# A change to a kernel

A Trainium2 kernel in raw Bass. Each change is traced through the code before it is run; then its result is given, and at the end why.

## The inputs

From the reference program:

~~~python
kernel_name = 'mk_xattn_ffn_d4_seqx_r8_7de162'
~~~

The reference program's inputs, by name, type and shape:

~~~text
x: float32 [16, 64, 256]
ctx_2048: float32 [16, 64, 256]
L0_xattn_w: float32 [256]
L0_xattn_u: float32 [256]
L0_ffn_W_gate: float32 [16, 256]
L0_ffn_W_qkv: float32 [768, 256]
L1_xattn_wq: float32 [256, 256]
L1_xattn_bq: float32 [256]
L1_xattn_wkv: float32 [512, 256]
L1_xattn_bkv: float32 [512]
L1_xattn_wp: float32 [256, 256]
L1_xattn_bp: float32 [256]
L1_ffn_input2: float32 [256, 256]
L1_ffn_scale: float32 []
L1_ffn_scale1: float32 []
L2_ffn_w_gate_up: float32 [2048, 256]
L2_ffn_w_proj: float32 [256, 1024]
L3_ffn_gate_w: float32 [8, 256]
L3_ffn_w1: float32 [8, 896, 256]
L3_ffn_w2: float32 [8, 256, 896]
L3_ffn_w3: float32 [8, 896, 256]
~~~

## The kernel

This version passes the check below. Parts that the changes do not touch are left out, as marked.

~~~python
from contextlib import ExitStack
import concourse.bass as bass
from concourse import mybir
F32 = mybir.dt.float32
BF16 = mybir.dt.bfloat16
I32 = mybir.dt.int32
U32 = mybir.dt.uint32
ALU = mybir.AluOpType
ACT = mybir.ActivationFunctionType
AX = mybir.AxisListType
P = 128
B, T, D = 16, 64, 256
N = B * T
NT = N // P
KC = D // P
H = 16
HD = D // H
HC = P // HD
NEG = -1e38
MASKED = -1e30
MAGIC = 1.5 * 2.0 ** 23
DH = 8
UNITS = N // DH
TU = P // DH
RING = 4
BEHIND = 12
F8_MAX = 448.0
F32_EPS = 2.0 ** -23
H6 = 4 * D
GROUP = 64
E8, I8 = 8, 896
ESIZE = 3 * I8 * D // P
SLOTS = (2 * N + E8 * (P - 1)) // P
STAGES = 8
class Chain:
    def __init__(self, eng, sem):
        self.eng, self.sem, self.n = eng, sem, 0
    def link(self, ins):
# ... lines 39 to 45 stand in the diff
        def sb(name, shape, dt=F32):
            return ctx.enter_context(nc.sbuf_tensor(name, shape, dt))
        def sem(name):
            return ctx.enter_context(nc.semaphore(name))
        class Signals(dict):
            def __init__(self, stage):
                self.stage = stage
            def __missing__(self, name):
                self[name] = sem(self.stage + name)
                return self[name]
        X = sb("X", [P, NT * D])
        XN = sb("XN", [P, NT * D])
        ident = sb("ident", [P, P])
        identb = sb("identb", [P, P], BF16)
        stats = sb("stats", [P, NT * 6])
        meanvar = sb("meanvar", [P, NT * 2])
        vareps = sb("vareps", [P, NT])
        rstd = sb("rstd", [P, NT])
        half_neg = sb("half_neg", [P, NT])
        WORDS = 8 * 21 * 256
        region = sb("region", [P, WORDS])
        top = [WORDS]
        def carve(*shape, dt=F32):
            n = 1
            for s in shape:
                n *= s
            words = n if dt in (F32, I32, U32) else (n + 1) // 2
            top[0] -= words
            assert top[0] >= 0, "the shared region is full"
            ap = region[:, top[0]:top[0] + words]
            if dt != F32:
                ap = ap.bitcast(dt)
            if len(shape) == 2:
                ap = ap.rearrange("p (a b) -> p a b", a=shape[0])
            if len(shape) == 3:
                ap = ap.rearrange("p (a b c) -> p a b c", a=shape[0], b=shape[1])
            if len(shape) == 4:
                ap = ap.rearrange("p (a b c d) -> p a b c d", a=shape[0], b=shape[1], c=shape[2])
            return ap
        bank = [ctx.enter_context(nc.psum_tensor(f"bank{i}", [P, 1024], F32)) for i in range(4)]
        def ps(b, lo=0, hi=512):
            return bank[b // 2][:, 512 * (b % 2) + lo:512 * (b % 2) + hi]
        C = carve(NT * D)
        CT = carve(KC, N)
        XT = carve(KC, N)
        wqkvT = carve(KC, 3 * D)
        wgT = carve(KC, H)
        wkvT = carve(KC, 2 * D)
        wqT = carve(KC, D)
        wpT = carve(KC, D)
        ucol, wcol, nucol, nwcol, bqcol, bkcol = (carve(KC) for _ in range(6))
# ... lines 97 to 107 stand in the diff
        s_ln = sem("norm_chain")
        s_var = sem("variance_ready")
        s_rstd = sem("rstd_ready")
        s_xn = sem("norm_ready")
        s_dve = sem("vector_chain")
        s_act = sem("scalar_chain")
        s_pool = sem("gpsimd_chain")
# ... lines 115 to 121 stand in the diff
        s_wps, s_wt = sem("weights_in_psum"), sem("weights_ready")
        s_dq = sem("weights_dequantised")
        mark = top[0]
        DEC, O, G, A, E, A2, E2, EV2, PS_, QS_, EV, DEN, NUM = ([carve(N + 4) for _ in range(KC)] for _ in range(13))
        wqs = carve(4, 4)
        top[0] = after_raw
        QT = carve(KC, N)
        KT = carve(KC, N)
        V = carve(NT, D)
        SEL = carve(NT, 2 * HD)
        OA = carve(NT, D)
        KBD = [[carve(HC, P) for _ in range(KC)] for _ in range(2)]
        VBD = [carve(2, 8, 2 * (HD + 1)) for _ in range(2)]
        SS = [carve(H * T) for _ in range(2)]
        PR = [carve(H * T) for _ in range(2)]
        PT = carve(H * T)
        tmp = carve(2 * D)
        nmx = carve(H)
        rec = carve(H)
        gate = carve(8, H)
        krep = carve(HC, HD)
        kTs = carve(P)
        headmask = carve(HC)
        revh = carve(H)
        causal = carve(HC, T, dt=BF16)
        causal_f = carve(T)
        at = Signals("a_")
        wide = sb("wide", [P, 22 * D])
        top[0] = WORDS - 2 * NT * D
        KS = [carve(TU, D, dt=BF16) for _ in range(RING)]
        QS = [carve(TU, D, dt=BF16) for _ in range(RING)]
        VT1 = carve(KC, UNITS + 1, 2 * DH)
        cpart = [carve(N * D // P, dt=BF16) for j in range(3)]
# ... lines 155 to 222 left out
        before = small(P // 2).bitcast(BF16)
# ... lines 224 to 245 left out
        def vec_norm(e, ch, s):
            if s:
                e.wait_ge(x_done, NT * s)
            else:
                e.wait_ge(ld["x"], 16)
# ... lines 251 to 255 left out
            ch.link(last)
            e.tensor_scalar(vareps[:, :], meanvar[:, 1:2 * NT:2], 1e-5, None, ALU.add).then_inc(s_var, 1)
            e.wait_ge(s_rstd, s + 1)
            for i in range(NT):
                e.tensor_scalar(XN[:, D * i:D * i + D], X[:, D * i:D * i + D], meanvar[:, 2 * i:2 * i + 1],
                                rstd[:, i:i + 1], ALU.subtract, ALU.mult).then_inc(s_xn, 1)
        def pool_norm(e, s):
            e.wait_ge(s_var, s + 1)
            e.tensor_tensor(rstd[:, :], vareps[:, :], half_neg[:, :], ALU.pow).then_inc(s_rstd, 1)
        def quantise(e, ch, src, dst, sc):
            ch.link(e.tensor_reduce(sc[:, 0:1], src, AX.X, ALU.max, apply_absolute_value=True))
            ch.link(e.tensor_scalar(sc[:, 1:2], sc[:, 0:1], 1.0 / 127.0, 1e-8, ALU.mult, ALU.max))
            ch.link(e.reciprocal(sc[:, 2:3], sc[:, 1:2]))
            ch.link(e.tensor_scalar(dst, src, sc[:, 2:3], 127.0, ALU.mult, ALU.min))
            ch.link(e.tensor_scalar(dst, dst, -127.0, MAGIC, ALU.max, ALU.add))
            return e.tensor_scalar(dst, dst, MAGIC, sc[:, 1:2], ALU.subtract, ALU.mult)
        def round_f8(e, ch, v, m, out_):
            ch.link(e.tensor_scalar(m.bitcast(U32), v.bitcast(U32), 0x7F800000, None, ALU.bitwise_and))
            ch.link(e.tensor_scalar(m, m, 2.0 ** -6, 1.5 * 2.0 ** 20, ALU.max, ALU.mult))
            ch.link(e.tensor_tensor(v, v, m, ALU.add))
            ch.link(e.tensor_tensor(v, v, m, ALU.subtract))
            ch.link(e.tensor_scalar(m, v, F8_MAX, -F8_MAX, ALU.min, ALU.max))
            ch.link(e.tensor_tensor(m, v, m, ALU.subtract))
            ch.link(e.tensor_scalar(m, m, 3e38, 0.0, ALU.mult, ALU.mult))
            return e.tensor_tensor(out_, v, m, ALU.add)
        def split3(e, ch, src, rest, parts):
            ch.link(e.tensor_copy(parts[0], src))
            ch.link(e.tensor_tensor(rest, src, parts[0], ALU.subtract))
            ch.link(e.tensor_copy(parts[1], rest))
            ch.link(e.tensor_tensor(rest, rest, parts[1], ALU.subtract))
            return e.tensor_copy(parts[2], rest)
        def w_blocks():
            def flat(dst, raw, rows):
# ... lines 289 to 296 stand in the diff
                if i >= 2:
                    e.wait_ge(a["s"], NT * s + i - 1)
                for c in range(1 if s == 0 else KC):
                    src = kTs if s == 0 else KT[:, c, P * i:P * i + P]
                    last = e.tensor_tensor(KBD[i % 2][c], src.unsqueeze(1).broadcast_to([P, HC, P]),
                                           headmask.unsqueeze(2).broadcast_to([P, HC, P]), ALU.mult)
                last.then_inc(a["kbd"], 1)
            if s == 0:
                for t in range(NT + 1):
                    if t >= 1:
                        e.wait_ge(a["kt"], t)
                        kbd(t - 1)
                    if t < NT:
                        e.wait_ge(a["sel"], t + 1)
                        if t >= 1:
                            e.wait_ge(a["ktps"], t)
                        e.tensor_copy(krep, SEL[:, t, 0:HD].unsqueeze(1).broadcast_to([P, HC, HD])).then_inc(a["krep"], 1)
            else:
                for i in range(NT):
                    e.wait_ge(a["k"], KC * (1 + i // 4))
                    kbd(i)
# ... lines 318 to 324 stand in the diff
                    f, hf = g % KC, g // KC
                    for c in range(KC):
                        last = e.matmul(ps(first + g), w[:, c, lo + P * f:lo + P * f + P], src[:, c, 512 * hf:512 * hf + 512],
                                        start=(c == 0), stop=(c == KC - 1))
                    last.then_inc(done, 1)
            e.wait_ge(s_turned, TURN[f"att{s}"] + 4)
            if s == 0:
# ... lines 332 to 337 stand in the diff
                    for c in range(KC):
                        last = e.matmul(ps(4 + i // 2, D * (i % 2), D * (i % 2) + D), CT[:, c, P * i:P * i + P],
                                        wkvT[:, c, D:2 * D], start=(c == 0), stop=(c == KC - 1))
                    last.then_inc(a["vps"], 1)
            def key_value(i):
                if i >= 2:
                    e.wait_ge(a["sel"], i - 1)
                    e.wait_ge(a["kt"], i - 1)
                if i >= 4:
                    e.wait_ge(a["o"], NT * s + i - 3)
                if i == 0:
                    e.wait_ge(a["q"], 4 * s + 4)
                for c in range(KC):
                    e.matmul(ps(4 + i % 2, 288, 288 + H), XT[:, c, P * i:P * i + P], wgT[:, c, :],
                             start=(c == 0), stop=(c == KC - 1))
                for c in range(KC):
                    last = e.matmul(ps(6 + i % 2), XT[:, c, P * i:P * i + P], wqkvT[:, c, D:3 * D],
                                    start=(c == 0), stop=(c == KC - 1))
                last.then_inc(a["kv"], 1)
            def key_T(i):
                e.wait_ge(a["krep"], i + 1)
                if i >= 4:
                    e.wait_ge(a["o"], NT * s + i - 3)
                e.transpose(ps(4 + i % 2, 320, 320 + P), krep.rearrange("p a b -> p (a b)"), ident[:, :]).then_inc(a["ktps"], 1)
            def sbank(i):
                return bank[0 if s == 0 or i % 2 == 0 else 3]
            def scores(i):
                e.wait_ge(a["kbd"], NT * s + i + 1)
                if s == 0:
                    if i >= 1:
                        e.wait_ge(a["ss"], NT * s + i)
                else:
                    if i == 0:
# ... lines 371 to 418 left out
            if s == 1:
                e.wait_ge(a["on"], NT)
                token_to_channel(XN, 0)
                e.wait_ge(s_turned, TURN["att1out"] + 4)
                for i in range(NT):
                    for c in range(KC):
                        last = e.matmul(ps(4 + i // 2, D * (i % 2), D * (i % 2) + D), XT[:, c, P * i:P * i + P],
                                        wpT[:, c, :], start=(c == 0), stop=(c == KC - 1))
                    last.then_inc(a["prj"], 1)
        def act_attention(e, ch, s, leave, turned):
            a = at
            turned(XT, 0, f"att{s}")
# ... lines 431 to 485 left out
            if s == 1:
                turned(XT, 0, "att1out")
        def vec_attention(e, ch, s):
# ... lines 489 to 497 left out
            def select(i):
                lg = ps(4 + i % 2, 288, 288 + H)
# ... lines 500 to 512 left out
                ind = gate[:, 2, :].unsqueeze(2).broadcast_to([P, H, HD])
# ... lines 514 to 520 left out
                ch.link(e.tensor_reduce(SEL[:, i, :].rearrange("p (s d) -> p s d", d=HD),
                                        tmp.rearrange("p (s h d) -> p s d h", h=H, d=HD), AX.X, ALU.add))
                e.tensor_scalar(SEL[:, i, HD:2 * HD], SEL[:, i, HD:2 * HD], gate[:, 5, 2:3], None, ALU.mult).then_inc(a["sel"], 1)
            def shift(i):
# ... lines 525 to 531 left out
                e.tensor_tensor(SS[i % 2].rearrange("p (h m) -> p h m", m=T), src,
                                gate[:, 6, :].unsqueeze(2).broadcast_to([P, H, T]), ALU.subtract).then_inc(a["ss"], 1)
# ... lines 534 to 538 left out
            def normalise(i):
                e.wait_ge(a["pv"], NT * s + i + 1)
                o = ps(4 + i % 2, 0, H * (HD + 1)).rearrange("p (h d) -> p h d", d=HD + 1)
                ch.link(e.reciprocal(rec.unsqueeze(2), o[:, :, HD:HD + 1]))
                dst = OA[:, i, :]
                ins = e.tensor_tensor(dst.rearrange("p (h d) -> p h d", d=HD), o[:, :, 0:HD],
                                      rec.unsqueeze(2).broadcast_to([P, H, HD]), ALU.mult)
# ... lines 546 to 569 left out
        def vec_f8(e, ch):
            e.wait_ge(f["ld"], 48)
# ... lines 572 to 634 left out
        def sp_channel(e):
            for half in range(2):
                sp_parts(e, c_dram, cpart, g5["cpart"], g5["cst"], half)
            e.wait_ge(g5["cst"], 16 * 3 * NT)
            e.wait_ge(g5["blank"], 1)
            for r in range(RING):
                e.dma_start(KS[r][ROWS:ROWS + 3, :, :], fill5[32:35, :].rearrange("p (u d) -> p u d", d=D))\
                    .then_inc(g5["kone"], 16)
            for i in range(RING):
                sp_stack_k(e, i)
            sp_parts(e, q_dram, qpart, g5["qpart"], g5["qst0"], 0)
            e.wait_ge(g5["qst0"], 16 * 5 * NT // 2)
            for i in range(NT // 2):
                sp_stack_q(e, i)
            sp_parts(e, q_dram, qpart, g5["qpart"], g5["qst1"], 1)
            e.wait_ge(g5["qst1"], 16 * 5 * NT // 2)
            for i in range(NT):
                if i + RING < NT:
                    sp_stack_k(e, i + RING)
                    sp_stack_q(e, i + RING)
                values_in(e, i)
        def maxima_in(e, i):
            e.wait_ge(g5[f"nst{i % 2}"], 16 * (i // 2 + 1))
            e.dma_start(QS[i % RING][ROWS:ROWS + 3, :, :].rearrange("j u d -> j (u d)"),
                        n_dram[i].rearrange("(j r) m -> j (r m)", j=3)).then_inc(g5[f"nm{i % 2}"], 16)
        def act_values_out(e, i):
            e.wait_ge(g5["o"], 4 * (i + 1))
            e.dma_start(o_dram[i].rearrange("q p d -> p q d"), OALL[i % 2]).then_inc(g5[f"ost{i % 2}"], 16)
        def values_in(e, i):
            e.wait_ge(g5[f"ost{i % 2}"], 16 * (i // 2 + 1))
            if i >= 2:
                e.wait_ge(x_done, 4 * NT + i - 1)
            v = o_dram[i].rearrange("q (g r) d -> (q g) r d", g=4)
# ... lines 668 to 673 stand in the diff
                cols = slice(half * h_, half * h_ + half)
                ch.link(split3(e, ch, C[:, cols], crest[:, cols], [c[:, cols] for c in cpart]))
                e.sem_inc(g5["cpart"], 1)
            for r in range(RING):
                for a in (KS[r], QS[r]):
                    ch.link(e.memset(a[64:P, :, :].rearrange("p u d -> p (u d)").bitcast(U32), 0))
            ch.link(e.memset(fill5[0:32, :], 0.0))
            ch.link(e.memset(fill5[32:64, :], 1.0))
            e.sem_inc(g5["blank"], 1)
            ch.link(e.memset(VT1, 1.0))
            ch.link(e.tensor_copy(VT1[:, :, 0:UNITS, 0:DH], CT.rearrange("p c (u k) -> p c u k", k=DH)))
            e.sem_inc(g5["vt"], 1)
        def pair_steps(fns):
            for w in range(PAIRS + max(lag for _, lag in fns) + 1):
                for fn, lag in fns:
                    if 0 <= w - lag < PAIRS:
                        fn(w - lag)
        def pe_channel(e):
            e.wait_ge(x_done, 4 * NT)
            e.wait_ge(g5["kone"], 16 * RING)
            e.wait_ge(g5["vt"], 1)
            def scores(w):
                i = w // TP5
                if w % TP5 == 0:
                    e.wait_ge(g5[f"ks{i % RING}"], 48 * (i // RING + 1))
                    e.wait_ge(g5[f"qs{i % RING}"], 64 * (i // RING + 1))
                for u in range(2):
                    n = 2 * w + u
                    if n >= 2:
                        e.wait_ge(g5["max"], n - 1)
                    for mc in range(KC):
                        last = e.matmul(ps(u, D * mc, D * mc + D), QS[i % RING][:, n % TU, P * mc:P * mc + P],
                                        KS[i % RING][:, n % TU, :], start=True, stop=True)
# ... lines 707 to 728 left out
            def values(w):
# ... lines 730 to 732 left out
                for nc_ in range(KC):
                    for u in range(2):
                        g = 2 * (w % 2) + u
                        n = 2 * w + u
                        flat = VT1[:, nc_, :, :].rearrange("p u k -> p (u k)")
                        last = e.matmul(ps(6, 0, D)[32 * g:32 * g + 32, :], flat[:, 2 * DH * n:2 * DH * n + 32],
# ... lines 739 to 806 left out
        def sp_ternary(e):
            e.wait_ge(x_done, 5 * NT)
            e.dma_start(tg_raw, L2_ffn_w_gate_up.rearrange("(r p) d -> p r d", p=P)).then_inc(g6["ld"], 16)
            e.dma_start(tp_raw, L2_ffn_w_proj.rearrange("(r p) d -> p r d", p=P)).then_inc(g6["ld"], 16)
        def vec_ternary_weights(e, ch):
            e.wait_ge(g6["ld"], 32)
            both = ((tg_raw.rearrange("p a b -> p (a b)"), tg.rearrange("p a b -> p (a b)"), 0),
                    (tp_raw.rearrange("p a b -> p (a b)"), tp.rearrange("p a b -> p (a b)"), 2 * H6 // P * D))
            for raw, w, lo in both:
# ... lines 816 to 832 left out
                e.tensor_tensor(w, w, pos, ALU.add).then_inc(g6["tern"], 1)
# ... lines 834 to 840 left out
        def vec_ternary(e, ch):
            vec_norm(e, ch, 5)
            vec_ternary_weights(e, ch)
            flat = [a.rearrange("p a b -> p (a b)") for a in x6]
            e.wait_ge(s_turned, TURN["tern"] + 4)
            split3(e, ch, XT6.rearrange("p a b -> p (a b)"), x6rest.rearrange("p a b -> p (a b)"), flat).then_inc(g6["x3"], 1)
# ... lines 847 to 878 left out
        def act_ternary(e, ch, turned):
            turned(XT6, 0, "tern")
            for g, (dst, _) in enumerate(t6_blocks()):
# ... lines 882 to 900 left out
        def pe_ternary(e, token_to_channel):
            e.wait_ge(s_xn, 6 * NT)
            token_to_channel(XN, 0)
            for g, (_, blocks) in enumerate(t6_blocks()):
                e.wait_ge(g6["tern"], 1 if g < 4 else 2)
                if g >= 4:
                    e.wait_ge(g6["w"], g - 3)
                for j, b in enumerate(blocks):
                    last = e.transpose(ps(g % 4 + 4).bitcast(BF16)[:, P * j:P * j + P], b, identb[:, :])
                last.then_inc(g6["wps"], 1)
            e.wait_ge(g6["w"], 6)
            e.wait_ge(g6["x3"], 1)
            def gate_up(i):
                for hf in range(2):
                    if i >= 1:
                        e.wait_ge(g6["h"], 2 * i + hf - 1)
                    for j in range(3):
                        for c in range(KC):
                            for gu in range(2):
                                lo = H6 * gu + 512 * hf
                                last = e.matmul(bank[hf][:, 512 * gu:512 * gu + 512], x6[j][:, c, P * i:P * i + P],
                                                guT[:, c, lo:lo + 512], start=(j == 0 and c == 0), stop=(j == 2 and c == KC - 1))
                    last.then_inc(g6["gu"], 1)
            def hidden_T(i):
                e.wait_ge(g6["h"], 2 * i + 2)
                if i >= 1:
                    e.wait_ge(g6["htA"], i)
                    e.wait_ge(g6["htD"], i)
                for k in range(H6 // P):
                    last = e.transpose(bank[2][:, P * k:P * k + P], H6B[i % 2][:, P * k:P * k + P], ident[:, :])
                last.then_inc(g6["tps"], 1)
            def project(i):
                e.wait_ge(g6["htA"], i + 1)
                e.wait_ge(g6["htD"], i + 1)
                if i >= 2:
                    e.wait_ge(x_done, 5 * NT + i - 1)
                for k in range(H6 // P):
                    last = e.matmul(ps(6 + i % 2, 0, D), HT6[i % 2][:, P * k:P * k + P], wpjT[:, k, :], start=(k == 0),
                                    stop=(k == H6 // P - 1))
# ... lines 940 to 945 stand in the diff
                    e.wait_ge(g7["p"], i - 1)
                for b in range(2):
                    rows = slice(T * b, T * b + T)
                    for ec in range(KC):
                        last = e.matmul(bank[i % 2][:, 512 * b + D * ec:512 * b + D * ec + D],
                                        C[rows, D * i + P * ec:D * i + P * ec + P], XN[rows, D * i:D * i + D],
                                        start=True, stop=True)
                last.then_inc(g7["s"], 1)
            def values(i):
                e.wait_ge(g7["vt"], i + 1)
                if i >= 2:
                    e.wait_ge(x_done, 6 * NT + i - 1)
                for b in range(2):
                    for ec in range(KC):
                        last = e.matmul(ps(4 + i % 2, 0, D)[T * b:T * b + T, :], VT7[i % 2][:, 2 * b + ec, :],
                                        PR7[i % 2][:, 2 * b + ec, :], start=(ec == 0), stop=(ec == KC - 1))
                last.then_inc(g7["o"], 1)
            tile_steps([(scores, 0), (values, 1)])
        def act_batch(e):
            for i in range(NT):
                e.wait_ge(g7["max"], i + 1)
                if i >= 2:
                    e.wait_ge(g7["o"], i - 1)
                    e.wait_ge(g7["vt"], i - 1)
                for j in range(4):
                    last = e.activation(PR7[i % 2][:, j, :], bank[i % 2][:, D * j:D * j + D], ACT.Exp,
                                        bias=nmax7[:, i % 2, j:j + 1], scale=D ** -0.5, accum_out=sum7[:, i % 2, j:j + 1])
                last.then_inc(g7["p"], 1)
        def vec_batch(e, ch):
            vec_norm(e, ch, 6)
            def maxima(i):
                e.wait_ge(g7["s"], i + 1)
                if i >= 2:
# ... lines 979 to 982 left out
            def weigh(i):
# ... lines 984 to 987 left out
                for b in range(2):
                    for ec in range(KC):
                        j = 2 * b + ec
                        last = e.tensor_scalar(VT7[i % 2][:, j, :], CT[:, ec, P * i + T * b:P * i + T * b + T],
# ... lines 992 to 1001 left out
        def sp_experts(e):
            e.wait_ge(x_done, 6 * NT)
            e.dma_start(gwT, L3_ffn_gate_w).then_inc(g8["gld"], 16)
# ... lines 1005 to 1063 left out
        def vec_experts(e, ch):
# ... lines 1065 to 1107 left out
            for k, o in enumerate(("o1", "o2")):
# ... lines 1109 to 1141 left out
        def act_experts(e, turned):
            turned(XT8, 0, "moe")
# ... lines 1144 to 1164 left out
        def pe_experts(e, token_to_channel):
            e.wait_ge(s_xn, 8 * NT)
            token_to_channel(XN, 0)
            e.wait_ge(s_turned, TURN["moe"] + 4)
# ... lines 1169 to 1189 left out
                off = expert(s)
                e.wait_ge(g8["xbT"], s + 1)
                hw = I8 // 2
                for hf in range(2):
                    if later(s, 1):
                        e.wait_ge(g8["h"], 2 * s + hf - 1)
                    for c in range(KC):
                        for gu in range(2):
                            last = e.matmul(bank[hf][:, 512 * gu:512 * gu + hw], xbT[par][:, P * c:P * c + P],
                                            region[:, bass.ds(off + (2 * gu + c) * I8 + hw * hf, hw)],
                                            start=(c == 0), stop=(c == KC - 1))
                    last.then_inc(g8["gu"], 1)
            def hidden_T(s, par):
                e.wait_ge(g8["h"], 2 * s + 2)
                if later(s, 1):
                    e.wait_ge(g8["htA"], s)
                    e.wait_ge(g8["htD"], s)
                for k in range(I8 // P):
                    last = e.transpose(bank[2][:, P * k:P * k + P], HB8[par][:, P * k:P * k + P], ident[:, :])
                last.then_inc(g8["tps"], 1)
            def down(s, par):
                off = expert(s)
                e.wait_ge(g8["htA"], s + 1)
                e.wait_ge(g8["htD"], s + 1)
                if later(s, 1):
                    e.wait_ge(g8["y"], s)
                for k in range(I8 // P):
                    last = e.matmul(ps(7, 0, D), HT8[par][:, P * k:P * k + P],
                                    region[:, bass.ds(off + 4 * I8 + D * k, D)], start=(k == 0), stop=(k == I8 // P - 1))
                last.then_inc(g8["out"], 1)
            slot_steps(e, [(rows_T, 0), (down, 3), (hidden_T, 2), (gate_up, 1)])
        block = ctx.enter_context(nc.Block())
        @block.sync
# ... lines 1223 to 1239 stand in the diff
                e.dma_start(fsc[:, 0:1], L1_ffn_scale.unsqueeze(0).partition_broadcast(P)).then_inc(f["ld"], 16)
                e.dma_start(fsc[:, 1:2], L1_ffn_scale1.unsqueeze(0).partition_broadcast(P)).then_inc(f["ld"], 16)
            if STAGES > 4:
                sp_channel(e)
            if STAGES > 5:
                sp_ternary(e)
            if STAGES > 7:
                sp_experts(e)
            e.wait_ge(x_done, NT * (STAGES - 1 + 1))
            e.dma_start(out.rearrange("(t b) s d -> (b s) t d", b=2),
                        X[:, :].rearrange("p (t d) -> p t d", d=D)).then_inc(s_out, 16)
            e.wait_ge(s_out, 16)
        @block.gpsimd
        def _(e):
            ch = Chain(e, s_pool)
            e.memset(half_neg[:, :], -0.5)
            ch.link(e.memset(ident[:, :], 0.0))
            ch.link(e.affine_select(out=ident[:, :], in_=ident[:, :], compare_op=ALU.not_equal, fill=1.0, base=0,
                                    pattern=[[-1, P]], channel_multiplier=1))
            e.tensor_copy(identb[:, :], ident[:, :]).then_inc(s_ident, 1)
            e.wait_ge(ld["cols"], 96)
            ch.link(e.tensor_scalar(nucol, ucol, -1.0, None, ALU.mult))
            ch.link(e.tensor_scalar(nwcol, wcol, -1.0, None, ALU.mult))
            for c in range(KC):
# ... lines 1264 to 1269 stand in the diff
                e.wait_ge(s_scan, c + 1)
                ch.link(e.tensor_tensor(DEN[c][:, 0:N], A[c][:, 0:N], QS_[c][:, 0:N], ALU.mult))
                e.tensor_tensor(DEN[c][:, 0:N], DEN[c][:, 0:N], E[c][:, 0:N], ALU.add).then_inc(s_den, 1)
            e.wait_ge(x_done, 1 * NT)
            ch.link(e.memset(headmask, 1.0))
            ch.link(e.affine_select(out=headmask, in_=headmask, compare_op=ALU.is_ge, fill=0.0, base=0,
                                    pattern=[[-HD, HC]], channel_multiplier=1))
            ch.link(e.affine_select(out=headmask, in_=headmask, compare_op=ALU.is_ge, fill=0.0, base=HD - 1,
                                    pattern=[[HD, HC]], channel_multiplier=-1))
            ch.link(e.iota(revh, [[-1, H]], base=H, channel_multiplier=0, allow_small_or_imprecise_dtypes=True))
            ch.link(e.memset(causal_f, 0.0))
            for b in range(2):
                ch.link(e.affine_select(out=causal_f[T * b:T * b + T, :], in_=causal_f[T * b:T * b + T, :],
                                        compare_op=ALU.is_ge, fill=MASKED, base=0, pattern=[[-1, T]],
                                        channel_multiplier=1))
            ch.link(e.tensor_copy(causal, causal_f.unsqueeze(1).broadcast_to([P, HC, T])))
            for v in VBD:
                ch.link(e.memset(v, 0.0))
            for v in VBD:
                for h2 in range(2):
                    e.memset(v[T * h2:T * h2 + T, :, :, (HD + 1) * h2 + HD:(HD + 1) * h2 + HD + 1], 1.0)\
                        .then_inc(at["consts"], 1)
            e.wait_ge(at["consts"], 4)
            for s in (0, 1):
                if STAGES > s + 1:
                    pool_norm(e, s + 1)
                    pool_attention(e, ch, s)
            if STAGES > 3:
                pool_norm(e, 3)
            if STAGES > 4:
                pool_channel(e, ch)
                pool_norm(e, 4)
                for i in range(NT):
                    maxima_in(e, i)
            if STAGES > 5:
                pool_ternary(e)
            if STAGES == 7:
                pool_norm(e, 6)
            if STAGES > 7:
                pool_experts(e, ch)
        @block.tensor
        def _(e):
            e.wait_ge(s_ident, 1)
            def token_to_channel(src, first):
                for g in range(2 * KC):
                    c, hf = g % KC, g // KC
                    for j in range(4):
                        i = 4 * hf + j
# ... lines 1318 to 1339 stand in the diff
                    last = e.transpose(ps(g % 4, at_, at_ + n), srcb, ident[0:n, 0:n])
                    at_ += n
                last.then_inc(s_wps, 1)
            for c in range(KC):
                e.wait_ge(s_yt, c + 1)
                if c == 0:
                    e.wait_ge(s_turned, TURN["wkv"] + 4)
                for hf in range(2):
                    for j in range(4):
                        i = 4 * hf + j
                        last = e.transpose(ps(4 + 2 * c + hf, P * j, P * j + P), NUM[c][:, P * i:P * i + P], ident[:, :])
                    last.then_inc(s_yps, 1)
            for s in (0, 1):
                if STAGES > s + 1:
                    pe_attention(e, s, token_to_channel)
            if STAGES > 3:
                pe_f8(e)
            if STAGES > 4:
                pe_channel(e)
            if STAGES > 5:
                pe_ternary(e, token_to_channel)
            if STAGES > 6:
                pe_batch(e)
            if STAGES > 7:
                pe_experts(e, token_to_channel)
        @block.scalar
        def _(e):
            ch = Chain(e, s_act)
            def turned(dst, first, what):
                leave(dst, first, s_turn, s_turned, base=TURN[what])
            def leave(dst, first, full, done, bias=None, base=0):
                for g in range(2 * KC):
                    c, hf = g % KC, g // KC
                    e.wait_ge(full, base + g + 1)
                    d = dst[:, c, 512 * hf:512 * hf + 512]
                    if bias is None:
# ... lines 1376 to 1382 stand in the diff
                g = G[c][:, 0:N]
                for (p, sp, bp), (q, sq, bq_), done in (((A2[c], 1.0, nwcol), (E2[c], -1.0, wcol), s_e2),
                                                        ((A[c], 1.0, ucol), (E[c], -1.0, nucol), s_e1)):
                    e.activation(p[:, 0:N], g, ACT.Relu, bias=bp[:, c:c + 1], scale=sp)
                    ch.link(e.activation(q[:, 0:N], g, ACT.Relu, bias=bq_[:, c:c + 1], scale=sq))
                    e.activation(p[:, 0:N], p[:, 0:N], ACT.Exp, scale=-1.0)
                    e.activation(q[:, 0:N], q[:, 0:N], ACT.Exp, scale=-1.0).then_inc(done, 1)
            for g, (dst, srcs) in enumerate(w_blocks()):
                e.wait_ge(s_wps, g + 1)
                n = dst.shape[1]
                e.activation(dst, ps(g % 4, 0, n), ACT.Copy).then_inc(s_wt, 1)
            for s in (0, 1):
                if STAGES > s + 1:
                    act_attention(e, ch, s, leave, turned)
            if STAGES > 3:
                act_f8(e)
            if STAGES > 4:
                act_channel(e)
            if STAGES > 5:
                act_ternary(e, ch, turned)
            if STAGES > 6:
                act_batch(e)
            if STAGES > 7:
                act_experts(e, turned)
        @block.vector
        def _(e):
            ch = Chain(e, s_dve)
            for c in range(KC):
                e.memset(O[c][:, 0:1], 0.0)
                e.memset(PS_[c][:, 0:1], 0.0)
                e.memset(QS_[c][:, 0:1], 0.0)
            vec_norm(e, ch, 0)
            s_dq_count = [1, 2, 3, 4]
            e.wait_ge(ld["wqp"], 32)
            for w in (wq_raw, wp_raw):
                for r in range(KC):
                    quantise(e, ch, w[:, r, :], w[:, r, :], wqs[:, 0, :]).then_inc(s_dq, 1)
                    e.wait_ge(s_dq, s_dq_count.pop(0))
            e.wait_ge(s_turned, TURN["wkv"] + 4)
            e.wait_ge(s_dec, KC)
            for c in range(KC):
# ... lines 1424 to 1430 stand in the diff
                e.tensor_tensor_scan(QS_[c][:, 1:N + 1], A2[c][:, 0:N], E2[c][:, 0:N], 0.0, ALU.mult, ALU.add).then_inc(s_scan, 1)
                ch.link(e.tensor_tensor_scan(PS_[c][:, 1:N + 1], A2[c][:, 0:N], EV2[c][:, 0:N], 0.0, ALU.mult, ALU.add))
                e.wait_ge(s_e1, c + 1)
                ch.link(e.tensor_tensor(NUM[c][:, 0:N], A[c][:, 0:N], PS_[c][:, 0:N], ALU.mult))
                e.wait_ge(s_den, c + 1)
                e.tensor_tensor(NUM[c][:, 0:N], NUM[c][:, 0:N], EV[c][:, 0:N], ALU.add)
                ch.link(e.reciprocal(DEN[c][:, 0:N], DEN[c][:, 0:N]))
                e.tensor_tensor(NUM[c][:, 0:N], NUM[c][:, 0:N], DEN[c][:, 0:N], ALU.mult).then_inc(s_yt, 1)
            Xv = X[:, :].rearrange("p (t d) -> p t d", d=D)
            for c in range(KC):
                for hf in range(2):
                    e.wait_ge(s_yps, 2 * c + hf + 1)
                    xs = Xv[:, 4 * hf:4 * hf + 4, P * c:P * c + P]
                    e.tensor_tensor(xs, xs, ps(4 + 2 * c + hf).rearrange("p (t d) -> p t d", d=P), ALU.add).then_inc(x_done, 2)
            for s in (0, 1):
                if STAGES > s + 1:
                    vec_attention(e, ch, s)
            if STAGES > 3:
                vec_f8(e, ch)
            if STAGES > 4:
                vec_channel(e, ch)
            if STAGES > 5:
                vec_ternary(e, ch)
            if STAGES > 6:
# ... lines 1455 to 1461 stand in the diff
    n = w.ndim
    w = w.reshape(*w.shape[:-1], w.shape[-1] // P, P)
    return w.transpose(*range(n - 2), n, n - 1, n - 2)
def kernel(**inputs):
    import numpy as _np
    import concourse.bacc as _bacc
    from concourse import mybir as _mybir
# ... lines 1469 to 1475 stand in the diff
    for name in _INS:
        a = _np.ascontiguousarray(inputs[name])
        arrays[f"in_{name}_dram"] = a
        args.append(nc.dram_tensor(f"in_{name}_dram", a.shape, _mybir.dt.from_np(a.dtype), kind="ExternalInput").ap())
    args.append(nc.dram_tensor("out_0_dram", (B, T, D), _mybir.dt.float32, kind="ExternalOutput").ap())
    program(nc, *args)
    r = _run(nc, [arrays], core_ids=[0])
    return r.results[0]["out_0_dram"]
~~~

## The check

Each version is built for the chip and then run in the instruction-level simulator with its race detector on. The run must end, and the outputs must be finite and agree with the reference within bounds. A version can fail by a data race, a semaphore race, a deadlock, NaN or inf, wrong values, a read of memory that it has not written, or a refusal by the build. The simulator fills memory that was never written with NaN and refuses most reads of bytes that still belong to an earlier tile.

## Change 1, to the kernel above

~~~diff
--- before.py
+++ after.py
@@ -39,7 +39,7 @@
         self.n = self.n + 1
         ins.then_inc(self.sem, 1)
         self.eng.wait_ge(self.sem, self.n)
-def program(nc, x, ctx_2048, L0_xattn_w, L0_xattn_u, L0_ffn_W_gate, L0_ffn_W_qkv, L1_xattn_wq, L1_xattn_bq,
+def program(nc, x, ctx_2048, ctx_channels, L0_xattn_w, L0_xattn_u, L0_ffn_W_gate, L0_ffn_W_qkv, L1_xattn_wq, L1_xattn_bq,
             L1_xattn_wkv, L1_xattn_bkv, L1_xattn_wp, L1_xattn_bp, L1_ffn_input2, L1_ffn_scale, L1_ffn_scale1,
             L2_ffn_w_gate_up, L2_ffn_w_proj, L3_ffn_gate_w, L3_ffn_experts, out):
     with ExitStack() as ctx:
@@ -97,11 +97,8 @@
         bvrow = carve(D)
         bprow = carve(D)
         after_weights = top[0]
-        wqkv_raw = carve(3 * KC, D)
-        wkv_raw = carve(2 * KC, D)
         wq_raw = carve(KC, D)
         wp_raw = carve(KC, D)
-        wg_raw = carve(D)
         after_raw = top[0]
         s_ident = sem("ident_ready")
         ld = Signals("loaded_")
@@ -115,7 +112,7 @@
         x_done = sem("residual_tiles_done")
         s_out = sem("out_stored")
         s_turn, s_turned = sem("turned_in_psum"), sem("turned_ready")
-        TURN = {n: 2 * KC * j for j, n in enumerate(("ctx", "wkv", "att0", "att1", "att1out", "tern", "moe"))}
+        TURN = {n: 2 * KC * j for j, n in enumerate(("wkv", "att0", "att1", "att1out", "tern", "moe"))}
         s_dec, s_g, s_e2, s_e1 = sem("decay_ready"), sem("gap_ready"), sem("state_factors"), sem("out_factors")
         s_scan, s_den, s_yt = sem("q_scanned"), sem("denominator_ready"), sem("wkv_ready")
         s_yps = sem("wkv_in_psum")
@@ -289,8 +286,7 @@
                 blocks = [raw[:, r, P * c:P * c + P] for c in range(KC) for r in range(rows)]
                 d = dst.rearrange("p a b -> p (a b)")
                 return [(d[:, 512 * g:512 * g + 512], blocks[4 * g:4 * g + 4]) for g in range(len(blocks) // 4)]
-            g = [(wgT.rearrange("p a b -> p (a b)"), [wg_raw[0:H, P * c:P * c + P] for c in range(KC)])]
-            return g + flat(wqkvT, wqkv_raw, 6) + flat(wkvT, wkv_raw, 4) + flat(wqT, wq_raw, 2) + flat(wpT, wp_raw, 2)
+            return flat(wqT, wq_raw, 2) + flat(wpT, wp_raw, 2)
         def pool_attention(e, ch, s):
             a = at
             def kbd(i):
@@ -318,7 +314,7 @@
         def pe_attention(e, s, token_to_channel):
             a = at
             e.wait_ge(s_xn, NT * (s + 2)) if s == 0 else e.wait_ge(a["oq"], NT)
-            e.wait_ge(s_wt, 1 + 3 + 2 + 1 + 1)
+            e.wait_ge(ld["wqkv"], 32) if s == 0 else e.wait_ge(s_wt, 2)
             token_to_channel(XN, 0)
             def project_T(w, lo, src, first, done):
                 for g in range(2 * KC):
@@ -332,6 +328,8 @@
                 project_T(wqkvT, 0, XT, 4, a["qps"])
             else:
                 project_T(wqT, 0, XT, 4, a["qps"])
+                e.wait_ge(ld["ctxT"], 16)
+                e.wait_ge(ld["wkv"], 16)
                 project_T(wkvT, 0, CT, 0, a["kps"])
                 e.wait_ge(a["q"], 4 * s + 4)
                 for i in range(NT):
@@ -668,6 +666,7 @@
             for dst, lo in ((NUM5, 0), (DEN5, DH)):
                 e.dma_start(dst[i % 2], v[:, lo:lo + DH, :])                    .then_inc(g5[f"oin{i % 2}"], 16)
         def pool_channel(e, ch):
+            e.wait_ge(ld["ctx"], 16)
             e.wait_ge(x_done, 3 * NT)
             half = N * D // P // 2
             for h_ in range(2):
@@ -940,6 +939,7 @@
                 last.then_inc(g6["prj"], 1)
             tile_steps([(gate_up, 0), (hidden_T, 1), (project, 2)])
         def pe_batch(e):
+            e.wait_ge(ld["ctx"], 16)
             e.wait_ge(s_xn, 7 * NT)
             def scores(i):
                 if i >= 2:
@@ -1223,17 +1223,18 @@
         def _(e):
             e.dma_start(X[:, :].rearrange("p (t d) -> p t d", d=D),
                         x.rearrange("(t b) s d -> (b s) t d", b=2)).then_inc(ld["x"], 16)
-            e.dma_start(C.rearrange("p (t d) -> p t d", d=D),
-                        ctx_2048.rearrange("(t b) s d -> (b s) t d", b=2)).then_inc(ld["ctx"], 16)
             for dst, src in ((ucol, L0_xattn_u), (wcol, L0_xattn_w), (bqcol, L1_xattn_bq), (bkcol, L1_xattn_bkv[0:D])):
                 e.dma_start(dst, src.rearrange("(c p) -> p c", p=P), allow_slow_non_contiguous=True).then_inc(ld["cols"], 16)
             for dst, src in ((bvrow, L1_xattn_bkv[D:2 * D]), (bprow, L1_xattn_bp)):
                 e.dma_start(dst, src.partition_broadcast(P)).then_inc(ld["cols"], 16)
             e.dma_start(wq_raw, L1_xattn_wq.rearrange("(r p) d -> p r d", p=P)).then_inc(ld["wqp"], 16)
             e.dma_start(wp_raw, L1_xattn_wp.rearrange("(r p) d -> p r d", p=P)).then_inc(ld["wqp"], 16)
-            e.dma_start(wqkv_raw, L0_ffn_W_qkv.rearrange("(r p) d -> p r d", p=P)).then_inc(ld["wqkv"], 16)
-            e.dma_start(wg_raw[0:H, :], L0_ffn_W_gate).then_inc(ld["wqkv"], 16)
-            e.dma_start(wkv_raw, L1_xattn_wkv.rearrange("(r p) d -> p r d", p=P)).then_inc(ld["wkv"], 16)
+            e.dma_start(CT, ctx_channels).then_inc(ld["ctxT"], 16)
+            e.dma_start(wqkvT, L0_ffn_W_qkv).then_inc(ld["wqkv"], 16)
+            e.dma_start(wgT, L0_ffn_W_gate).then_inc(ld["wqkv"], 16)
+            e.dma_start(wkvT, L1_xattn_wkv).then_inc(ld["wkv"], 16)
+            e.dma_start(C.rearrange("p (t d) -> p t d", d=D),
+                        ctx_2048.rearrange("(t b) s d -> (b s) t d", b=2)).then_inc(ld["ctx"], 16)
             if STAGES > 3:
                 e.wait_ge(x_done, 3 * NT)
                 e.dma_start(q2_raw, L1_ffn_input2.rearrange("(c p) d -> p c d", p=P)).then_inc(f["ld"], 16)
@@ -1264,6 +1265,7 @@
                 ch.link(e.tensor_copy(DEC[c][:, 0:N], wcol[:, c:c + 1].broadcast_to([P, N])))
                 e.memset(DEC[c][:, 0:N:T], NEG).then_inc(s_dec, 1)
             pool_norm(e, 0)
+            e.wait_ge(ld["ctxT"], 16)
             for c in range(KC):
                 e.wait_ge(s_e1, c + 1)
                 ch.link(e.tensor_tensor(EV[c][:, 0:N], E[c][:, 0:N], CT[:, c, :], ALU.mult))
@@ -1318,22 +1320,12 @@
                         last = e.transpose(ps(first + g, P * j, P * j + P), src[:, D * i + P * c:D * i + P * c + P],
                                            ident[:, :])
                     last.then_inc(s_turn, 1)
-            e.wait_ge(ld["ctx"], 16)
-            token_to_channel(C, 0)
             e.wait_ge(s_xn, NT)
             token_to_channel(XN, 4)
             blocks = w_blocks()
             for g, (_, srcs) in enumerate(blocks):
                 if g == 0:
-                    e.wait_ge(ld["wqkv"], 32)
-                if g == 4:
-                    e.wait_ge(ld["wkv"], 16)
-                if g == 6:
                     e.wait_ge(s_dq, 4)
-                if g < 4:
-                    e.wait_ge(s_turned, TURN["ctx"] + g + 1)
-                if g >= 4:
-                    e.wait_ge(s_wt, g - 3)
                 at_ = 0
                 for srcb in srcs:
                     n = srcb.shape[0]
@@ -1376,7 +1368,6 @@
                         e.activation(d, ps(first + g), ACT.Copy).then_inc(done, 1)
                     else:
                         e.activation(d, ps(first + g), ACT.Identity, bias=bias[:, c:c + 1]).then_inc(done, 1)
-            turned(CT, 0, "ctx")
             turned(XT, 4, "wkv")
             for c in range(KC):
                 e.wait_ge(s_g, c + 1)
@@ -1424,7 +1415,7 @@
                 ch.link(e.tensor_tensor_scan(O[c][:, 1:N + 1], DEC[c][:, 0:N], XT[:, c, :], NEG, ALU.add, ALU.max))
                 ch.link(e.tensor_tensor(G[c][:, 0:N], XT[:, c, :], O[c][:, 0:N], ALU.subtract))
                 e.memset(G[c][:, 0:N:T], -NEG).then_inc(s_g, 1)
-            e.wait_ge(s_turned, TURN["ctx"] + 4)
+            e.wait_ge(ld["ctxT"], 16)
             for c in range(KC):
                 e.wait_ge(s_e2, c + 1)
                 ch.link(e.tensor_tensor(EV2[c][:, 0:N], E2[c][:, 0:N], CT[:, c, :], ALU.mult))
@@ -1455,7 +1446,7 @@
                 vec_batch(e, ch)
             if STAGES > 7:
                 vec_experts(e, ch)
-_INS = ['x', 'ctx_2048', 'L0_xattn_w', 'L0_xattn_u', 'L0_ffn_W_gate', 'L0_ffn_W_qkv', 'L1_xattn_wq', 'L1_xattn_bq',
+_INS = ['x', 'ctx_2048', 'ctx_channels', 'L0_xattn_w', 'L0_xattn_u', 'L0_ffn_W_gate', 'L0_ffn_W_qkv', 'L1_xattn_wq', 'L1_xattn_bq',
         'L1_xattn_wkv', 'L1_xattn_bkv', 'L1_xattn_wp', 'L1_xattn_bp', 'L1_ffn_input2', 'L1_ffn_scale', 'L1_ffn_scale1',
         'L2_ffn_w_gate_up', 'L2_ffn_w_proj', 'L3_ffn_gate_w', 'L3_ffn_experts']
 def _channel_rows(w):
@@ -1469,7 +1460,9 @@
     from concourse.bass_utils import run_bass_kernel_spmd as _run
     nc = _bacc.Bacc("TRN2", target_bir_lowering=False, num_devices=1)
     inputs = dict(inputs)
-    inputs["L3_ffn_gate_w"] = _channel_rows(_np.asarray(inputs["L3_ffn_gate_w"]))
+    for name in ("L0_ffn_W_gate", "L0_ffn_W_qkv", "L1_xattn_wkv", "L3_ffn_gate_w"):
+        inputs[name] = _channel_rows(_np.asarray(inputs[name]))
+    inputs["ctx_channels"] = _channel_rows(_np.asarray(inputs["ctx_2048"]).reshape(N, D))
     inputs["L3_ffn_experts"] = _np.concatenate(
         [_channel_rows(_np.asarray(inputs[n])).reshape(E8, P, -1) for n in ("L3_ffn_w1", "L3_ffn_w3", "L3_ffn_w2")], axis=2)
     arrays, args = {}, []
~~~

### Trace

1. Hunks in order.
   - Signature: adds `ctx_channels`.
   - Carve: drops `wqkv_raw`, `wkv_raw`, `wg_raw`.
   - `TURN`: loses "ctx".
   - `w_blocks`: keeps only wq and wp.
   - `pe_attention`: the wait becomes `ld["wqkv"]` 32 for s == 0 and `s_wt` 2 for s == 1. Waits on `ctxT` and `wkv` come before the s == 1 projection of CT.
   - `pool_channel` and `pe_batch`: each gains `ld["ctx"]` 16.
   - SP: loads CT, wqkvT, wgT, wkvT directly; the load of C comes last.
   - Pool and Vector: each waits on `ctxT`.
   - PE: loses the transposes of C and the waits inside the weight loop other than `s_dq` 4.
   - ACT: loses `turned(CT, 0, "ctx")`.
   - Host: `_INS` gains a name, and `_channel_rows` is applied to four weights and to ctx.

2. Host shapes. `_channel_rows` on ctx (1024, 256) reshapes to (1024, 2, 128), then transposes with n = 2 by (2, 1, 0) to (128, 2, 1024). CT is `carve(KC, N)`, that is [128, 2, 1024]. The old token order was `(t b) s d -> (b s) t d`, so tile t, row b*64+s is flat row 128t + 64b + s, which is the order of `reshape(N, D)`. For weights, the projection reads `wqkvT[:, c, lo + ...]` with 3D = 768 columns, so the host needs (768, 256) to give (128, 2, 768). The old raw view `(r p) d` with r = 6 confirms the 768 rows. The gate (16, 256) gives (128, 2, 16), and wkv gives (128, 2, 512). All fit the DMA destinations, fp32 to fp32 with a contiguous last dim.

3. Space and overlap. The drop frees 1536 + 1024 + 256 = 2816 words, so `after_raw` rises by 2816. Both the DEC group and the QT group start from `after_raw`, so both rise together. wq_raw and wp_raw still lie above them. Does a later buffer now meet one of the shifted ones? KS, QS and so on start at `WORDS - 2 * NT * D`. `pool_channel` writes them after `x_done` 3*NT, which follows the attention stages. Buffers in the left-out lines cannot be judged. No fault shows.

4. Readers of the DMA-loaded names. CT is read:
   - by Pool in `EV`, behind the new `e.wait_ge(ld["ctxT"], 16)`;
   - by Vector in `EV2`, behind its own;
   - by PE at s == 1, behind `ctxT`;
   - by Pool again in the VT1 copy and by Vector in `weigh`, each later on an engine that has already waited.
   wqkvT and wgT are read by PE at s == 0 after `ld["wqkv"]` 32, which is two DMAs of 16, the full count. wkvT waits on 16. C is read by Pool's `split3` and by PE's batch scores, each behind `ctx` 16. Reads in left-out lines are unseen. The printed reads are covered.

5. Counts. "wkv" now has base 0 in `TURN`. PE's first `token_to_channel` is XN into banks 4..7 and ACT's first `turned` is `turned(XT, 4, "wkv")`, so `s_turn` 1..4 meets base 0. The next use, att0, has base 4. They agree. `flat(wqT, wq_raw, 2)` gives 4 source blocks and one group, and so does wp, so there are two groups. `s_wps` reaches 2 and `s_wt` reaches 2. The wait `s_wt` 2 can be met, so no hang appears.

6. Waits removed with the blocks in the PE weight loop. Groups g = 0 and 1 write `ps(0)` and `ps(1)`. Nothing wrote these banks before, since the C transposes are gone, so dropping the "ctx" turned wait and `s_wt, g - 3` is sound. The wait `s_dq` 4 at g == 0 covers both raw sources.

7. After that, who protects banks 0 and 1? ACT reads them in `e.activation(dst, ps(g % 4, 0, n), ACT.Copy).then_inc(s_wt, 1)`. The next PE writer of bank 0 is att0's `token_to_channel(XN, 0)`, whose g = 0 writes `ps(0)` and g = 1 writes `ps(1)`. Formerly `e.wait_ge(s_wt, 8)` stood before it for both s. Now at s == 0 only `ld["wqkv"]` 32 and `s_xn` 16 stand there. Neither names ACT's copies.

8. Does another chain carry the order from ACT's copies to PE?
   - `s_xn` 16 comes from Vector's norm 1, which needs `x_done` 8 and `s_rstd` 2.
   - `x_done` 8 needs `s_yps` 4 from PE, which needs `s_yt` 2 from Vector and `s_turned` 4.
   - `s_yt` 2 needs `s_e1` 2 and `s_den` 2. ACT increments `s_e1` for c = 1 in the loop that precedes its weight copies, so it says nothing about those copies.
   - `s_turned` 4 also comes earlier on ACT.
   - Pool's chain to `s_rstd` 2 passes `s_e1`, `s_scan`, `x_done` 8 and `at["consts"]` (its own increments), then `s_var`. None comes from ACT after the copies.
   The bodies of `vec_norm` (251 to 255) and the start of `vec_attention` (489 to 497) are unseen and are not counted on. `token_to_channel` as printed has no wait inside.

9. Does PE order alone help? The weight transposes precede att0 on PE, but the conflicting access is ACT's read. ACT's later `turned(XT, 0, "att0")` waits for PE, not the reverse. So the ACT read of banks 0 and 1 and the PE write of the same banks are ordered by nothing printed. In time the copies probably end far earlier, since norm 1 follows a long Vector sequence, but no semaphore says so. The Trainium skill on PSUM says that a TensorE write and a ScalarE read in one bank and quadrant must be kept apart by a semaphore; the hardware neither stalls nor arbitrates.

10. The rest, briefly. At s == 1 `s_wt` 2 covers wqT and wpT, which only PE reads there. Loading C last only delays `ctx`, which is waited for at stage 5. PE's `ctx` wait in `pe_batch` precedes its scores. These hold.

11. Weighing: data and shapes hold, and the counts can all be met. The one fault is the lost wait on `s_wt` before att0 writes banks 0 and 1. It leaves the pair unordered on every schedule, so a race detector that works by ordering should report it; a detector that looks only at actual overlap might let it through, and an unseen wait could close it. The forecast is a PSUM data race.

Verdict before the run: it fails with a data race (chance of passing: 24 in 100).

### Result

The version failed with a data race.

~~~text
PsumBankConflict: PSUM bank conflict (core 0): PE WRITE(bank0) and the earlier Activation READ(bank0) both use PSUM bank 0, partitions 0-31, and nothing orders them: the earlier instruction is Activation instruction #21 and engine PE is only synchronized with Activation instructions through #20.
Prior Instruction I-4602 : ACT Activation wait:S[weights_in_psum]>=1 out=[dt.float32@region_set+33760:[[43008, 128], [1, 512]]] in=[dt.float32@bank0_set:[[1024, 128], [1, 512]], 0, 1, 0] func=ActivationFunctionType.Copy  update:S[weights_ready]++1
Current Instruction I-742 :  PE Matmult wait:S[loaded_wqkv]>=32 out=[dt.float32@bank0_set:[[1024, 128], [1, 128]]] in=[dt.float32@ident_set:[[128, 128], [1, 128]], dt.float32@XN_set:[[2048, 128], [1, 128]]] start_tensor_calc=True stop_tensor_calc=True is_transpose=True tile_size=(128, 128) tile_position=(0, 0) 
~~~

## Trying a fix

Step 7 found it. The PE write of bank0 after `loaded_wqkv` >= 32 is att0's first transpose of `XN`; Activation #21 is the first weight copy, reading bank0 after `weights_in_psum` >= 1. PE is synchronised only through #20. PE needs `s_wt` 2 for both copies.

~~~diff
--- before.py
+++ after.py
@@ -315,5 +315,7 @@
             a = at
             e.wait_ge(s_xn, NT * (s + 2)) if s == 0 else e.wait_ge(a["oq"], NT)
-            e.wait_ge(ld["wqkv"], 32) if s == 0 else e.wait_ge(s_wt, 2)
+            if s == 0:
+                e.wait_ge(ld["wqkv"], 32)
+            e.wait_ge(s_wt, 2)
             token_to_channel(XN, 0)
             def project_T(w, lo, src, first, done):
~~~

Both ACT weight copies now precede every att0 write to banks 0 and 1. The two groups raise `s_wt` to exactly 2, and ACT makes those copies before attention, from transposes already issued by PE, so no deadlock arises. The `wqkv` loads stay guarded. The remaining risk is a second race or a buffer overlap in left-out lines that the first failure hid, which seems small. Chance of passing: 87 in 100.

The patched version passed the check.

The pass confirms that the wait on `s_wt` 2 closes the reported pair and that no second fault was hidden from this check; the patched version was not run on a chip. The patch cures the fault, since PE now really waits for both ACT copies. It asks slightly more than the conflict needs, since att0's first transposes, into bank 0, also wait for the copy out of bank 1. The direct loads stay.

## Why change 1 failed

Before the change, `e.wait_ge(s_wt, 1 + 3 + 2 + 1 + 1)`, a wait for 8, stood ahead of `token_to_channel(XN, 0)` for both s. It covered the prepared weights and also ACT's reads of the banks. The rule that PE and ACT may not share a bank and quadrant at once comes from the PSUM page of the Trainium skill. A chip raises the error only when the two accesses actually overlap in time.

The trace in hindsight. Steps 7 and 8 decided it, and they hold: the lost `s_wt` wait, then the chain that reaches ACT only as far as its last `s_e1`. The message settles the doubts in step 11: the check reports by missing order, and no unseen wait closes the pair, in the bodies of `vec_norm` and `vec_attention` or elsewhere. Step 9's "probably end far earlier" is a timing guess that no run tested. Steps 3 and 10 are consistent with the patched version, which keeps those parts and passes.

To carry over. When loading weights directly removes the need to wait for prepared weights, check whether that same semaphore wait also protected PSUM banks that another engine still drains before PE writes them again.
